# A change to a kernel

A Trainium2 kernel in raw Bass. Each change is traced through the code before it is run; then its result is given, and at the end why.

## The inputs

The reference program's inputs, by name, type and shape:

~~~text
L0_attn_x: float32 [4, 2048, 256]
L0_attn_w_qkv: float32 [768, 256]
L0_attn_w_out: float32 [256, 256]
L0_ffn_w_router: float32 [8, 256]
L0_ffn_w_gate: float32 [512, 256]
L0_ffn_w_down: float32 [8, 256, 512]
L0_c: float32 [4, 256]
L0_wmod: float32 [256, 1536]
~~~

## The kernel

This version passes the check below. Parts that the changes do not touch are left out, as marked.

~~~python
from contextlib import ExitStack
import concourse.bass as bass
from concourse import mybir
F32 = mybir.dt.float32
BF16 = mybir.dt.bfloat16
F32R = mybir.dt.float32r
I32 = mybir.dt.int32
ALU = mybir.AluOpType
ACT = mybir.ActivationFunctionType
AX_X = mybir.AxisListType.X
P = 128
D = 256
DC = D // P
# ... lines 14 to 16 left out
VW = 32
CH = P // 2
# ... lines 19 to 26 left out
GW = GT * P
# ... lines 28 to 43 left out
def adaln_block(nc, x, wqkv, wo, wr, wg, wd, c, wmod, out, xe, mod_rows):
    with ExitStack() as ctx:
# ... lines 46 to 49 left out
        def sem(name):
            return ctx.enter_context(nc.semaphore(name))
        X = sb("X", [P, TILES, D])
        QT = sb("QT", [P, 2, DC, GW])
        QM = sb("QM", [P, 2, 2, DC, P])
        KT = sb("KT", [P, 2, DC, GW])
# ... lines 56 to 62 left out
        Sbd = sb("Sbd", [P, 4, DC, 2, VW])
        Snew = sb("Snew", [P, 2, DC * 2, SW])
        OTs = sb("OTs", [P, 2, DC, 2, CH])
# ... lines 66 to 81 left out
        tri64 = sb("tri64", [P, CH])
        before = sb("before", [P, P], BF16)
# ... lines 84 to 100 left out
        st2 = sb("st2", [P, GT, 6])
        mv2 = sb("mv2", [P, GT, 2])
        vp2 = sb("vp2", [P, GT])
        rs2 = sb("rs2", [P, GT])
        nm2 = sb("nm2", [P, GT])
        nb2 = sb("nb2", [P, GT])
        den = sb("den", [P, H])
        rden = sb("rden", [P, H])
        lg = sb("lg", [P, GT, E])
        lmax = sb("lmax", [P, GT])
        lp = sb("lp", [P, GT, E])
        lp2 = sb("lp2", [P, GT, E])
        cand = sb("cand", [P, GT, E])
        rk = sb("rk", [P, 2, GT])
        oh = sb("oh", [P, 2, GT, E])
        m2 = sb("m2", [P, GT])
        masks = sb("masks", [P, GT + 2, E], BF16)
        mask, macc = masks[:, 1:GT + 1, :], [masks[:, 0, :], masks[:, GT + 1, :]]
        drop = sb("drop", [P, GT, E])
        pbase = sb("pbase", [P, GT, E])
        pick = sb("pick", [P, 2, GT, E])
        slot = sb("slot", [P, 2, GT])
        sloti = sb("sloti", [P, 2, 2, GT], I32)
        keep = sb("keep", [P, 2, GT])
        ee = sb("ee", [P, GT, E])
        e12 = sb("e12", [P, 2, GT])
        esum = sb("esum", [P, GT])
        gk = sb("gk", [P, 2, GT])
        with ExitStack() as attention:
            Sm = attention.enter_context(nc.sbuf_tensor("Sm", [P, 2, H, P], F32))
        QS = sb("QS", [P, 2, FC, BW], F32R)
        KS = sb("KS", [P, 2, DC, BW], F32R)
        VS = sb("VS", [P, 2, DC, BW], F32R)
        w_d_lo = sb("w_d_lo", [P, FC, D], F32R)
        Smf = Sm[:].rearrange("p a h i -> p (a h i)")
        def Smh(tp):
            return Sm[:, tp].rearrange("p h i -> p (h i)")[:, 0:H * CH].rearrange("p (r m i) -> p r m i", r=4, i=CH)
        w_ogs = [w_og[:], Smf[:, H * CH:H * CH + DC * D].rearrange("p (c n) -> p c n", c=DC)]
        tmp, sgn = (KT[0:BATCH, 1, i, :].rearrange("p (k d) -> p k d", k=2) for i in range(2))
        wmod_sb = Smf[:, 0:DC * 6 * D].rearrange("p (a n) -> p a n", a=DC)
        KTf = KT[:].rearrange("p a c n -> p (a c n)")
        QTf = QT[:].rearrange("p a c n -> p (a c n)")
        EXf = EX[:].rearrange("p a n -> p (a n)")
        Hf = Hrow[:].rearrange("p a t r -> p (a t r)")
        w_qkv_raw = Hf[:, 0:DC * 3 * D].rearrange("p (c n) -> p c n", c=DC)
        mod12 = Hf[0:BATCH, 2048:2048 + 4 * D].rearrange("p (k d) -> p k d", k=4)
        w_g_raw = h2T[:]
        hT_raw = Smf[:, 3 * DC * GW:4 * DC * GW].rearrange("p (c n) -> p c n", c=DC)
        VAf = VA[:].rearrange("p a t h w -> p (a t h w)")
        hid_raw = [VAf[:, i * 1024:(i + 1) * 1024].rearrange("p (f n) -> p f n", f=FC) for i in range(2)]
        qs_flat = QS[:].rearrange("p a f n -> p (a f n)")
        wq_flat = w_qkv[:].rearrange("p k c n -> p (k c n)")
        hid = [[a[:, k * 1024:(k + 1) * 1024].rearrange("p (f n) -> p f n", f=FC) for k in range(2)]
               for a in (qs_flat, hT[:].rearrange("p a c n -> p (a c n)"))]
        WD_raw = [N1[:], h2T[:].rearrange("p c n -> p (c n)").rearrange("p (f n) -> p f n", f=FC)]
        WD = [[wq_flat[:, k * 1024:(k + 1) * 1024].rearrange("p (f n) -> p f n", f=FC) for k in range(2)],
              [wq_flat[:, 2048:3072].rearrange("p (f n) -> p f n", f=FC), w_d_lo[:]]]
        Xr = [Hrow[:, i // 2, (i % 2) * 2:(i % 2) * 2 + 2, :] for i in range(4)]
        Xr.append(QTf[:, 0:2 * ROW].rearrange("p (a r) -> p a r", a=2))
        XT = [a.rearrange("p (k c n) -> p k c n", k=2, c=DC)
              for a in (KS[:].rearrange("p k c n -> p (k c n)"), VS[:].rearrange("p k c n -> p (k c n)"))]
        Ys = [EXf[:, i * 512:(i + 1) * 512].rearrange("p (a n) -> p a n", a=2) for i in range(2)]
        bs = [VAf[:, 2048 + i * 16:2064 + i * 16] for i in range(2)]
        desti = [sb(f"desti{i}", [P, 2], I32) for i in range(2)]
        PJ0 = ps("PJ0")
        PM = ctx.enter_context(nc.psum_tensor("PM", [P, 2, 512], F32))
        PJ, MD = [PJ0[:], PM[:, 0, :]], PM[:, 1, :]
# ... lines 168 to 174 stand in the diff
        pos_pj = PJ[1][:, 0:GT * E].rearrange("p (t e) -> p t e", t=GT)
        last_lg = KR[:, 0:GT * 32].rearrange("p (t w) -> p t w", t=GT)
        last_pos = KR[:, 256:256 + GT * E].rearrange("p (t e) -> p t e", t=GT)
        def pos_of(g):
            return last_pos if g == GROUPS - 1 else pos_pj if g == GROUPS - 2 else pos_sb
        x_in = [sem("x_in0"), sem("x_in1")]
        w_in = sem("w_in")
        wq_in = sem("wq_in")
        wm_in = [sem("wm_in_sa_ca"), sem("wm_in_rest")]
        c_in = sem("c_in")
        init_out = sem("init_out")
        fills = sem("fills")
        consts = sem("consts")
        wipe = sem("wipe")
        ones_set = sem("ones_set")
        c_silu = sem("c_silu")
        mod_mm = sem("mod_mm")
        mod_ev = sem("mod_ev")
        mb_ev = sem("mb_ev")
        gate_fix = sem("gate_fix")
        gb_in = [sem("gb_in0"), sem("gb_in1")]
        mb_in = sem("mb_in")
        dve_setup = sem("dve_setup")
        bn1 = sem("bn1")
        ag1 = sem("ag1")
        vpe1 = sem("vpe1")
        pow1 = sem("pow1")
        rstd1 = sem("rstd1")
        n1_ready = sem("n1_ready")
        pj_full = sem("pj_full")
        pj_read = sem("pj_read")
        phi_done = sem("phi_done")
        w_hi = sem("w_hi")
        w_lo = sem("w_lo")
        h_raw = sem("h_raw")
# ... lines 210 to 215 stand in the diff
        ak_done = sem("ak_done")
        state_full = sem("state_full")
        state_read = sem("state_read")
        sbd_half = sem("sbd_half")
        sbd_done = sem("sbd_done")
        av_done = sem("av_done")
        ot_done = sem("ot_done")
        on_full = sem("on_full")
        den_done = sem("den_done")
        rden_done = sem("rden_done")
        an_done = sem("an_done")
        op_full = sem("op_full")
        w_og_done = sem("w_og_done")
        x1_done = sem("x1_done")
        bn2 = sem("bn2")
        ag2 = sem("ag2")
        vpe2 = sem("vpe2")
        pow2 = sem("pow2")
        rstd2 = sem("rstd2")
        n2_ready = sem("n2_ready")
        h2_scaled = sem("h2_scaled")
        h2_done = sem("h2_done")
        h2t_full = sem("h2t_full")
        h2t_done = sem("h2t_done")
        back_full = sem("back_full")
        rows_out = sem("rows_out")
        wr_zero = sem("wr_zero")
        lgt_full = sem("lgt_full")
        lgt_done = sem("lgt_done")
        lg_full = sem("lg_full")
        taken = sem("taken")
        route = sem("route")
        gexp = sem("gexp")
        numbered = sem("numbered")
        col2_full = sem("col2_full")
        col2_done = sem("col2_done")
        pos_full = sem("pos_full")
        breath = sem("breath")
        rested = sem("rested")
        sent = [sem("sent0"), sem("sent1")]
        rows_in = [sem(f"rows_in{i}") for i in range(BS)]
        wd_in = [sem("wd_in0"), sem("wd_in1")]
        xt_full = sem("xt_full")
        xt_hi = sem("xt_hi")
        xt_lo = sem("xt_lo")
        wd_hi = sem("wd_hi")
        wd_lo = sem("wd_lo")
        gate_full = sem("gate_full")
        silu_done = sem("silu_done")
        hid_hi = sem("hid_hi")
        hid_lo = sem("hid_lo")
        y_full = sem("y_full")
        meta = sem("meta")
        ys_done = sem("ys_done")
        y_sent = [sem("y_sent0"), sem("y_sent1")]
        stored = sem("stored")
        N_CONST = 13
        block = ctx.enter_context(nc.Block())
        def at_least(eng, s, n):
            if not (isinstance(n, int) and n <= 0):
                eng.wait_ge(s, n)
        def run_slots(slot, early=None):
            for n in range(-8, TILES + 10):
                slot(n // 8, n % 8, n)
                if early and n < 8:
                    early(n + 8)
        def tile_ok(n):
            return 0 <= n < TILES
# ... lines 284 to 294 left out
        def part(k):
            return slice(CH * k, CH * k + CH)
# ... lines 297 to 361 left out
        def _(pool):
# ... lines 363 to 370 left out
            pool.memset(Sbd[:], 0.0).then_inc(consts, 1)
# ... lines 372 to 396 left out
            def slot_(it, j, n):
                T = it * 8 + j
                G = it * 2 + j // 4
                gn, q, gp, tp = n // 4, j % 4, (j // 4) % 2, j % 2
# ... lines 401 to 416 left out
                def modulate():
                    hp = 1 - gp
# ... lines 419 to 421 left out
                    if gn >= 3 and q == 2:
                        pool.wait_ge(sent[hp], 128 * ((it - 1) if gp == 0 else it))
# ... lines 424 to 439 left out
                def send_row(t, k, par=1 - gp):
# ... lines 441 to 443 left out
                paced = tile_ok(n) and group_ok(gn - 3)
# ... lines 445 to 448 left out
                def last_deviations(t0, t1, part):
                    ts = slice(t0, t1)
                    pool.wait_ge(vpe2, GROUPS - 1 + part)
                    pool.tensor_tensor(rs2[:, ts], vp2[:, ts], mhalf[:, ts], ALU.pow).then_inc(pow2, 1)
                    pool.wait_ge(pow2, GROUPS - 1 + part)
                    pool.tensor_tensor(nb2[:, ts], nm2[:, ts], rs2[:, ts], ALU.mult).then_inc(rstd2, 1)
                if n == TILES - 1:
                    pool.wait_ge(sc_full, TILES)
# ... lines 457 to 488 left out
                if paced and q == 1:
                    pool.wait_ge(sc_full, T + 1)
# ... lines 491 to 498 left out
                if paced and q == 2:
                    pool.wait_ge(sc_full, T + 1)
# ... lines 501 to 511 left out
                if n == 0 or (tile_ok(n) and n % TPB == TPB - 2 and n // TPB + 1 < BATCH):
# ... lines 513 to 559 left out
        def _(act):
# ... lines 561 to 592 left out
            def stage1_qk(G, m, npar, n_next):
# ... lines 594 to 599 left out
                dst = KT if m < 2 else QT
# ... lines 601 to 621 left out
            def rows_kept(g, half):
                late = g - GROUPS + 2
                act.wait_ge(sent[g % 2], 128 * (GROUPS // 2 - 1))
                act.wait_ge(back_full, 2 * late + half + 1)
                act.activation(Hrow[:, g % 2, 2 * half:2 * half + 2, 0:D],
                               PJ[half * late][:].rearrange("p (t d) -> p t d", t=2), ACT.Copy).then_inc(rows_out, 1)
# ... lines 628 to 635 left out
            def last_group():
# ... lines 637 to 646 left out
                for half in range(2):
                    rows_kept(GROUPS - 1, half)
# ... lines 649 to 662 left out
            def next_tile_queries(n):
                q1, g1 = (n + 1) % 4, (n + 1) // 4
                act.wait_ge(phi_done, 4 * g1 + 4)
                if n >= 1:
                    act.wait_ge(sc_full, n)
                for odd in range(2):
                    act.activation(QM[:, (n + 1) % 2, odd], QT[:, g1 % 2, :, q1 * P:(q1 + 1) * P], ACT.Copy,
                                   scale=parity[:, odd:odd + 1]).then_inc(q_masked, 1)
            def columns_and_keys(n):
                c0, c1 = (0 if tile_ok(n - 1) else D), (2 * D if tile_ok(n + 1) else D)
                act.wait_ge(ak_full, n + 2)
                at_least(act, op_full, n - 1)
                at_least(act, state_full, n + 1 if tile_ok(n) else n)
# ... lines 676 to 684 left out
            def slot_(it, j, n):
                T, G = n, n // 4
                gn, q, gp = n // 4, n % 4, (n // 4) % 2
                npar, nx = 1 - gp, n // 4 + 1
# ... lines 689 to 723 left out
                if tile_ok(n) and tile_ok(n + 1) and q == 0:
                    next_tile_queries(n)
                if tile_ok(n):
                    act.wait_ge(av_done, T + 1)
                    at_least(act, on_full, T)
                    act.activation(OTs[:].rearrange("p b c k i -> p k b c i"), OB, ACT.Copy
# ... lines 730 to 738 left out
                if tile_ok(n) and tile_ok(n + 1) and q != 0:
# ... lines 740 to 772 left out
                if n >= 2:
                    act.wait_ge(gate_full, 2 * (S - 1))
                act.activation(XT[s % 2][:, 0].rearrange("p c n -> p (c n)"), PJ[s % 2][:],
                               ACT.Copy).then_inc(xt_hi, 1)
            def down_hi(ep, k, n):
                act.wait_ge(wd_in[k], 16 * (ep + 1))
                if n >= 1:
                    act.wait_ge(y_full, 2 * (ep * 2 + k - 1) * BS)
                act.activation(WD[k][0], WD_raw[k], ACT.Copy).then_inc(wd_hi, 1)
            def step_b(ep, s, n, last):
                if not (last and s >= 2 * BS - 2):
                    slots_hi(*((ep, s + 2) if s + 2 < 2 * BS else (ep + 1, s + 2 - 2 * BS)), n + 2)
                if not (last and s == 2 * BS - 1):
                    e1, s1 = (ep, s + 1) if s + 1 < 2 * BS else (ep + 1, 0)
                    hidden(e1, s1, n + 1)
                if s % BS == 1 and not (last and s >= BS):
                    down_hi(*((ep, 1, n // 10) if s < BS else (ep + 1, 0, 1)))
            down_hi(0, 0, 0)
            for s in range(2):
                slots_hi(0, s, s)
            hidden(0, 0, 0)
            for s in range(2 * BS):
                step_b(0, s, s, False)
            with act.Fori(1, E // 2 - 1) as ep:
                for s in range(2 * BS):
                    step_b(ep, s, 10, False)
            for s in range(2 * BS):
                step_b(E // 2 - 1, s, 10, True)
        @block.vector
        def _(dve):
            dve.memset(VA[:], 1.0).then_inc(dve_setup, 1)
            dve.wait_ge(ones_set, 1)
            def early(j):
                if j == 2:
                    dve.wait_ge(consts, N_CONST)
                    dve.tensor_reduce(parity[:, 0:1], pairmask[:], AX_X, ALU.add).then_inc(gate_fix, 1)
                    dve.wait_ge(gate_fix, 1)
                    dve.tensor_scalar(parity[:, 1:2], parity[:, 0:1], -1.0, 1.0, ALU.mult, ALU.add).then_inc(dve_setup, 1)
                    dve.wait_ge(dve_setup, 2)
                    for cc in range(DC):
                        dve.tensor_copy(headmask[:, 2 * cc:2 * cc + 2, :],
                                        parity[:].unsqueeze(2).to_broadcast([P, 2, SW])).then_inc(dve_setup, 1)
                    dve.scalar_tensor_tensor(tri64[:], tri[:, 0:CH], tri[:, CH - 1:CH], tri[:, CH:P], ALU.subtract,
                                             ALU.add).then_inc(dve_setup, 1)
                    dve.wait_ge(wq_in, 16)
                    dve.wait_ge(rstd1, 1)
                    dve.tensor_copy(w_qkv[:, 0], w_qkv_raw).then_inc(w_hi, 1)
                    dve.wait_ge(w_hi, 1)
                    dve.tensor_tensor(w_qkv[:, 1], w_qkv_raw, w_qkv[:, 0].bitcast(F32), ALU.subtract).then_inc(w_lo, 1)
                if j == 4:
                    for cidx in range(DC):
                        dve.wait_ge(h_hi, cidx + 1)
                        dve.tensor_tensor(hT[:, 1, cidx, :], hT_raw[:, cidx, :], hT[:, 0, cidx, :].bitcast(F32),
                                          ALU.subtract).then_inc(h_lo, 1)
                    dve.wait_ge(mod_mm, 3)
                    dve.tensor_copy(mod12[:, 0:2, :], OBm).then_inc(gate_fix, 1)
                    dve.tensor_scalar(mod12[:, 2, :], SBm[:, 0, :], 1.0, None, ALU.add)
                    dve.tensor_copy(mod12[:, 3, :], SBm[:, 1, :]).then_inc(gate_fix, 1)
                    dve.wait_ge(gate_fix, 3)
                    gate = mod12[:, 0:4:3, :]
                    dve.scalar_tensor_tensor(tmp, gate, -1.0, gate, ALU.mult, ALU.max)
                    dve.tensor_scalar(sgn, gate, 0.0, 2.0, ALU.is_ge, ALU.mult).then_inc(gate_fix, 1)
                    dve.wait_ge(gate_fix, 4)
                    dve.tensor_scalar(tmp, tmp, 0.25, None, ALU.max).then_inc(mb_ev, 1)
                    dve.wait_ge(mb_ev, 1)
                    dve.scalar_tensor_tensor(gate, sgn, -1.0, tmp, ALU.add, ALU.mult).then_inc(gate_fix, 1)
                if j == 10:
                    dve.wait_ge(w_hi, 2)
                    dve.tensor_tensor(w_g[:, 1], w_g_raw, w_g[:, 0].bitcast(F32), ALU.subtract).then_inc(w_lo, 1)
            OBm, SBm = (a[0:BATCH, :].rearrange("p (k d) -> p k d", k=2) for a in SC)
            def masked_scores(T):
                dve.wait_ge(sc_full, T + 1)
                at_least(dve, av_done, T - 1)
                if T == 0:
                    dve.wait_ge(dve_setup, 5)
                for b in range(2):
                    dve.tensor_tensor(Smh(T % 2)[:, 2 * b:2 * b + 2],
                                      SCW[:, 2 * b:2 * b + 2, 0:2 * P].rearrange("p r (m i) -> p r m i", i=CH),
                                      tri64[:].unsqueeze(1).unsqueeze(1).to_broadcast([P, 2, 4, CH]),
                                      ALU.mult).then_inc(sm_done, 1)
            def normalise_heads(T, first, second):
                on = MD.rearrange("p (h w) -> p h w", h=H)
                dve.wait_ge(on_full, T + 1)
                dve.tensor_scalar(den[:].unsqueeze(2), on[:, :, DH:DH + 1], DEN_EPS, None, ALU.max).then_inc(den_done, 1)
                first()
                dve.wait_ge(den_done, T + 1)
                dve.reciprocal(rden[:], den[:]).then_inc(rden_done, 1)
                second()
                dve.wait_ge(rden_done, T + 1)
                at_least(dve, ak_full, T + 1)
                dve.tensor_tensor(An[:], on[:, :, 0:DH], rden[:].unsqueeze(2).to_broadcast([P, H, DH]),
                                  ALU.mult).then_inc(an_done, 1)
            def state_at(m):
                return Sbd[:, m % 4].rearrange("p c s w -> p (c s) w")[:, :, 0:SW]
            def state(n, first, second):
                t = n + 1
                dve.wait_ge(state_full, t + 1)
                if t == 0:
                    dve.wait_ge(dve_setup, 4)
                at_least(dve, sbd_half, t)
                at_least(dve, sbd_done, t)
                dve.tensor_tensor(Snew[:], PM[:, :, 0:DC * 2 * SW].rearrange("p k (h w) -> p k h w", h=DC * 2),
                                  headmask[:].unsqueeze(1).to_broadcast([P, 2, DC * 2, SW]), ALU.mult
                                  ).then_inc(state_read, 1)
                first()
                dve.wait_ge(state_read, t + 1)
                dve.tensor_tensor(state_at(2 * t + 1), state_at(2 * t), Snew[:, 0], ALU.add).then_inc(sbd_half, 1)
                second()
                dve.wait_ge(sbd_half, t + 1)
                if (t + 1) % TPB == 0:
                    dve.memset(state_at(2 * t + 2), 0.0).then_inc(sbd_done, 1)
                else:
                    dve.tensor_tensor(state_at(2 * t + 2), state_at(2 * t + 1), Snew[:, 1], ALU.add).then_inc(sbd_done, 1)
            def phi(G, m, npar):
                N = G + 1
                dst = (KT if m < 2 else QT)[:, npar, m % 2, :]
                dve.wait_ge(pj_read, 6 * N + m + 1)
                dve.scalar_tensor_tensor(dst, dst, 1.0, EX[:, m % 2, :], ALU.add, ALU.min).then_inc(phi_done, 1)
            one_each = e12[:, 0, :].unsqueeze(2)
            def ln_tail(st, mv, vp, nm, s_ag, s_vp, count):
                for t in range(GT):
                    dve.bn_aggr(mv[:, t, :], st[:, t, :]).then_inc(s_ag, 1)
                dve.wait_ge(s_ag, 4 * count)
                dve.scalar_tensor_tensor(nm[:].unsqueeze(2), mv[:, :, 0:1], -1.0, one_each, ALU.mult, ALU.mult)
                dve.scalar_tensor_tensor(vp[:].unsqueeze(2), mv[:, :, 1:2], LN_EPS, one_each, ALU.add, ALU.mult
                                         ).then_inc(s_vp, 1)
            def ln1_stats(G, gp):
                L = G + 2
                dve.wait_ge(x_in[gp], 16 * (L // 2 + 1))
                for t in range(GT):
                    dve.bn_stats(st1[:, t, :], X[:, L * GT + t, :]).then_inc(bn1, 1)
            revb = rev[:].unsqueeze(1).to_broadcast([P, GT, E])
            def wide(a):
                return a.unsqueeze(2).to_broadcast([P, GT, E])
            def done(ins):
                ins.then_inc(route, 1)
            def choose(g, k):
                of = lg[:]
                if k > 0:
                    dve.wait_ge(route, NR * g + k)
                elif g == GROUPS - 1:
                    dve.wait_ge(lgt_full, GROUPS)
                else:
                    dve.wait_ge(taken, g + 1)
                if g == GROUPS - 1:
                    of = last_lg[:, :, 0:E]
                if k == 0:
# ... lines 920 to 994 left out
            def last_deviations(t0, t1, part, between):
# ... lines 996 to 1014 left out
            def slot_(it, j, n):
                T, G = n, n // 4
                gn, q, gp = n // 4, n % 4, (n // 4) % 2
                npar = 1 - gp
# ... lines 1019 to 1036 left out
                if tile_ok(n):
# ... lines 1038 to 1047 left out
                if q == 0 and group_ok(gn + 2) and gn >= 1:
                    ln1_stats(G, gp)
# ... lines 1050 to 1052 left out
                if n >= -1 and tile_ok(n + 1):
# ... lines 1054 to 1057 left out
                if tile_ok(n - 1):
# ... lines 1059 to 1064 left out
                if tile_ok(n):
# ... lines 1066 to 1069 left out
                if tile_ok(n - 1) and n != TILES - 1:
# ... lines 1071 to 1074 left out
                if q == 0 and group_ok(gn + 2) and gn < 1:
                    ln1_stats(G, gp)
# ... lines 1077 to 1096 left out
            def slot_meta(ep, s, n):
                S, par = ep * (2 * BS) + s, s % 2
                t = bs[par]
                first, other, wa, wb, w = (t[:, 2 * i:2 * i + 2].unsqueeze(2) for i in range(5))
# ... lines 1101 to 1106 left out
                dve.tensor_copy(desti[par][:].unsqueeze(2), row[:, :, D + 2:D + 3]).then_inc(meta, 1)
                dve.wait_ge(meta, 5 * S + 1)
                dve.tensor_scalar(other, first, -1.0, 1.0, ALU.mult, ALU.add).then_inc(meta, 1)
                dve.tensor_tensor(wa, row[:, :, D:D + 1], first, ALU.mult)
                dve.wait_ge(meta, 5 * S + 3)
                dve.tensor_tensor(wb, row[:, :, D + 1:D + 2], other, ALU.mult).then_inc(meta, 1)
                dve.wait_ge(meta, 5 * S + 4)
                dve.tensor_tensor(w, wa, wb, ALU.add).then_inc(meta, 1)
            def weighted_rows(ep, s):
                S, par = ep * (2 * BS) + s, s % 2
                dve.wait_ge(meta, 5 * S + 5)
                for a in range(2):
                    dve.wait_ge(y_full, 2 * S + 1 + a)
                    dve.scalar_tensor_tensor(Ys[par][:, a, :], ((MA, KR), (MD, SB))[par][a][:, 0:D],
                                             bs[par][:, 8 + a:9 + a], Xr[s % BS][:, a, D + 4:ROW],
                                             ALU.mult, ALU.mult).then_inc(ys_done, 1)
            def step_b(ep, s, n, last):
                if not (last and s + 2 >= 2 * BS):
                    slots_lo(ep * (2 * BS) + s + 2, s % 2)
                slot_meta(ep, s, n)
                if not (last and s + 1 >= 2 * BS):
                    hidden_lo(ep * (2 * BS) + s + 1, (s + 1) % 2)
                weighted_rows(ep, s)
            slots_lo(0, 0)
            slots_lo(1, 1)
            hidden_lo(0, 0)
            for s in range(2 * BS):
                step_b(0, s, s, False)
            with dve.Fori(1, E // 2 - 1) as ep:
                for s in range(2 * BS):
                    step_b(ep, s, 10, False)
            for s in range(2 * BS):
                step_b(E // 2 - 1, s, 10, True)
        @block.tensor
        def _(pe):
            mm = pe.matmul
            def spin(bank, count):
                for i in range(count):
                    pe.transpose(bank[:, (i % 4) * P:(i % 4 + 1) * P], ident[:], ident[:])
            pe.wait_ge(c_silu, 1)
            pe.wait_ge(wm_in[0], 16)
            for m in range(2 * DC):
                for k in range(DC):
                    last = mm(MA[:, m * BATCH:(m + 1) * BATCH], wmod_sb[:, k, m * P:(m + 1) * P], cS[:, k, 0:BATCH],
                              start=(k == 0), stop=(k == DC - 1))
            last.then_inc(mod_mm, 1)
            pe.wait_ge(dve_setup, 1)
            pe.wait_ge(consts, N_CONST)
            def modulation(hh):
                if hh == 0:
                    pe.wait_ge(wm_in[1], 16)
                for k in range(DC):
                    last = mm(SC[hh][0:BATCH, :], cS[:, k, :], wmod_sb[:, k, (2 + 2 * hh) * D:(4 + 2 * hh) * D],
                              start=(k == 0), stop=(k == DC - 1))
                last.then_inc(mod_mm, 1)
            def early(j):
                if j == 4:
                    modulation(0)
                    modulation(1)
                if j == 7:
                    pe.wait_ge(w_in, 48)
            def scores(T):
                q, gp = T % 4, (T // 4) % 2
                if T == 0:
                    pe.wait_ge(gate_fix, 3)
                pe.wait_ge(q_masked, 2 * T + 2)
                at_least(pe, ot_done, T)
                for cc in range(DC):
                    for k in range(2):
                        for r in range(4):
                            rows = slice(32 * r, 32 * r + 32)
# ... lines 1178 to 1184 stand in the diff
                    pe.wait_ge(an_done, n)
                    a = An[:].rearrange("p h e -> p (h e)")
                    for cc in range(DC):
                        last = pe.transpose(MD[:, cc * P:(cc + 1) * P], a[:, cc * P:(cc + 1) * P], ident[:])
                if tile_ok(n + 1):
                    t = n + 1
                    pe.wait_ge(phi_done, 4 * (t // 4) + 2)
                    at_least(pe, ak_done, n + 1)
                    for cc in range(DC):
                        last = pe.transpose(MD[:, D + cc * P:D + (cc + 1) * P],
                                            KT[:, (t // 4) % 2, cc, (t % 4) * P:(t % 4 + 1) * P], ident[:])
                last.then_inc(ak_full, 1)
# ... lines 1197 to 1215 stand in the diff
                            for a in range(4):
                                r, s = 2 * b + a // 2, a % 2
                                last = mm(OB[32 * a:32 * a + SW, k, b, cc, :], VA[part(k), gp, q, head(cc, r, s), :],
                                          Smh(T % 2)[part(k), r, 2 * cc + s, :], start=False, stop=True,
                                          skip_group_check=True)
                last.then_inc(av_done, 1)
            def add_to_state(n, g, routed, step):
                t = n + 1
                q, gp = t % 4, (t // 4) % 2
                pe.wait_ge(ak_done, n + 2)
                if q % 2 == 0:
                    pe.wait_ge(pj_read, 6 * (t // 4) + 5 + q // 2)
                N = n // 4 + 1
                if n >= 0:
                    if n % 4 == 0:
                        pe.wait_ge(pj_read, 6 * (n // 4) + 6)
                    elif group_ok(N):
                        if n % 4 == 1:
                            pe.wait_ge(h_raw, 2 * N + 2)
                        else:
                            pe.wait_ge(pj_read, 6 * N + 2 * (n % 4) - 2)
                    if routed and step == "columns":
                        pe.wait_ge(h2t_done, 2 * g + 2)
                    if routed and step in ("first", "pick"):
                        pe.wait_ge(taken, g + 1)
                    if n == TILES - 2:
                        pe.wait_ge(h2t_done, 2 * (GROUPS - 2) + 2)
                else:
                    pe.wait_ge(pj_read, 4)
                for cc in range(DC):
                    for k in range(2):
                        for r in range(4):
                            h = head(cc, r, 0)
                            last = mm(PM[32 * r:32 * r + 32, k, cc * 2 * SW:(cc + 1) * 2 * SW],
                                      Kn[part(k), cc * P + 32 * r:cc * P + 32 * r + 32],
                                      VA[part(k), gp, q, h:h + 2, :].rearrange("p s w -> p (s w)"),
                                      start=True, stop=True, skip_group_check=True)
                last.then_inc(state_full, 1)
            def head_rows(T):
                pe.wait_ge(ot_done, T + 1)
                pe.wait_ge(state_read, min(T + 2, TILES))
                g, step = routing(T)
                if group_ok(g) and step == "columns":
                    pe.wait_ge(lgt_done, g + 1)
                for i in range(4):
                    cc, b = i // 2, i % 2
                    last = pe.transpose(MD[:, i * P:(i + 1) * P], OTs[:, b, cc].rearrange("p k i -> p (k i)"), ident[:])
                last.then_inc(on_full, 1)
            def out_product(T):
                if T % TPB == 0:
                    pe.wait_ge(w_og_done, T // TPB + 1)
                pe.wait_ge(ak_done, T + 3)
                at_least(pe, x1_done, T)
                g, step = routing(T + 1)
                if group_ok(g) and step == "place" and g < GROUPS - 2:
                    pe.wait_ge(route, NR * g + 15)
                for cc in range(DC):
                    last = mm(SB[:, 0:D], ATs[:, cc, :], w_ogs[T // TPB % 2][:, cc, :], start=(cc == 0), stop=(cc == DC - 1))
                last.then_inc(op_full, 1)
            def stage1_transposes(G, gn, cidx):
                N = G + 1
                if cidx == 0:
                    pe.wait_ge(n1_ready, 4 * N + 4)
                    at_least(pe, pj_read, 6 * N)
                    if group_ok(gn - 2):
                        pe.wait_ge(h2t_done, 2 * (G - 2) + 2)
                    if G >= 0:
# ... lines 1283 to 1286 left out
            def stage1_qk(G, m):
# ... lines 1288 to 1295 left out
                for i, (hp, wp) in enumerate(SPLIT):
                    for cc in range(DC):
                        if m == 0 and hp == 1:
                            pe.wait_ge(h_lo, 2 * N + cc + 1)
                        last = mm(PJ[m % 2][:], w_qkv[:, wp, cc, (m + 2) % 4 * P:((m + 2) % 4 + 1) * P], hT[:, hp, cc, :],
                                  start=(cc + i == 0), stop=(cc == DC - 1 and i == len(SPLIT) - 1))
                last.then_inc(pj_full, 1)
            def stage1_v(G, u):
                N = G + 1
                pe.wait_ge(pj_read, 6 * N + 3 + u)
                for t in range(2):
                    for cc in range(DC):
                        for i, (hp, wp) in enumerate(SPLIT):
                            last = mm(PJ[u][:, t * D:(t + 1) * D],
# ... lines 1310 to 1339 left out
            def logits(g):
                pe.wait_ge(state_read, TILES if g == GROUPS - 2 else 4 * g + 10)
                pe.wait_ge(h2t_done, 2 * g + 2)
                for cc in range(DC):
                    for t in range(GT):
                        last = mm(lgt_of(g)[32 * t:32 * t + 32, :], w_r[:, cc, :], h2T[:, cc, t * P:(t + 1) * P],
                                  start=(cc == 0), stop=(cc == DC - 1), skip_group_check=True)
                last.then_inc(lgt_full, 1)
            def logit_rows(g, gn):
                pe.wait_ge(lgt_done, g + 1)
                if group_ok(gn + 1):
                    pe.wait_ge(h_raw, 2 * (gn + 1) + 1)
                pe.transpose(PJ[1][:, P:2 * P], lgT[:], ident[:]).then_inc(lg_full, 1)
            def rows_back(g, half):
                late = g - GROUPS + 2
                pe.wait_ge(h2t_done, 2 * g + 2 + 2 * late)
                if late == 0:
                    at_least(pe, rows_out, half)
                for t in (2 * half, 2 * half + 1):
                    for cc in range(DC):
                        last = pe.transpose(PJ[half * late][:, (t % 2) * D + cc * P:(t % 2) * D + (cc + 1) * P],
                                            h2T[:, cc, t * P:(t + 1) * P], ident[:])
                last.then_inc(back_full, 1)
            def last_columns(t0, t1):
                pe.wait_ge(n2_ready, 4 * (GROUPS - 1) + t1)
                pe.wait_ge(rows_out, 2)
                pe.wait_ge(route, NR * (GROUPS - 2) + 15)
                for cc in range(DC):
                    for t in range(t0, t1):
                        last = pe.transpose(PJ[cc][:, t * P:(t + 1) * P], N1[:, t, cc * P:(cc + 1) * P], ident[:])
                    last.then_inc(h2t_full, 1)
            def last_logits(t0, t1):
                pe.wait_ge(ot_done, TILES)
                pe.wait_ge(h2t_done, 2 * GROUPS + (0 if t0 == 0 else 2))
                for t in range(t0, t1):
                    for cc in range(DC):
                        last = mm(last_lg[:, t, :], h2T[:, cc, t * P:(t + 1) * P], w_r[:, cc, :],
                                  start=(cc == 0), stop=(cc == DC - 1), skip_group_check=True)
                if t1 == GT:
                    last.then_inc(lgt_full, 1)
            def last_group():
                spin(SC[0], 7)
                columns_and_keys(TILES)
                spin(SC[0], 2)
                out_product(TILES - 1)
                last_columns(0, GT - 1)
                spin(SC[0], 5)
                last_logits(0, GT - 1)
                last_columns(GT - 1, GT)
                spin(SC[0], 4)
                last_logits(GT - 1, GT)
                for half in range(2):
                    rows_back(GROUPS - 1, half)
                spin(SC[0], 6)
                positions(GROUPS - 1, GROUPS)
            def positions(g, gn):
                pe.wait_ge(route, NR * g + 13)
                if g < GROUPS - 2:
                    pe.wait_ge(x1_done, 4 * gn + (3 if g < GROUPS - 3 else 2) - 1)
                elif g == GROUPS - 2:
                    pe.wait_ge(taken, g + 1)
                all_ = pos_of(g)
                mm(all_, before[:], mask, start=True, stop=True, skip_group_check=True)
                for t in range(GT - 1):
                    mm(all_[:, t + 1:GT, :], ones[:], mask[:, t:t + 1, :].to_broadcast([P, GT - 1 - t, E]),
                       start=False, stop=True, skip_group_check=True)
                mm(all_, ones[:], macc[g % 2].unsqueeze(1).to_broadcast([P, GT, E]), start=False, stop=True,
                   skip_group_check=True).then_inc(pos_full, 1)
            def slot_(it, j, n):
                G, gn, q = n // 4, n // 4, n % 4
                stage1 = group_ok(gn + 1)
                g, step = routing(n)
                routed = group_ok(g)
                if n >= TILES:
# ... lines 1414 to 1421 stand in the diff
                    columns_and_keys(n)
                if n == TILES - 3:
                    second_columns()
                if routed and step == "columns":
                    h2_transposes(g, gn)
                if stage1:
                    if q == 1:
                        stage1_qk(G, 0)
                    elif q == 2:
                        stage1_qk(G, 2)
                    elif q == 3:
                        stage1_v(G, 0)
                if routed and step == "place":
                    positions(g, gn)
                if n == TILES - 2:
# ... lines 1437 to 1444 stand in the diff
                    from_tile(n)
                if routed and step == "columns":
                    logits(g)
                if n == -1:
                    scores(0)
                if stage1 and q == 0:
                    stage1_transposes(G, gn, 0)
                    stage1_transposes(G, gn, 1)
                if tile_ok(n - 1):
                    out_product(n - 1)
                if tile_ok(n):
                    head_rows(n)
                if stage1 and q > 0 and n >= -1:
                    pe.wait_ge(state_read, n + 2)
                if stage1:
                    if q == 1:
                        if group_ok(gn - 2):
                            pe.wait_ge(taken, G - 2 + 1)
                        stage1_qk(G, 1)
                    elif q == 2:
                        stage1_qk(G, 3)
                    elif q == 3:
                        stage1_v(G, 1)
                if n == TILES - 2:
                    logits(GROUPS - 2)
                if n == TILES - 1:
                    positions(GROUPS - 2, GROUPS)
                    rows_back(GROUPS - 2, 1)
            run_slots(slot_, early)
            pe.wait_ge(route, NR * GROUPS)
            pe.wait_ge(w_lo, 2)
            pe.wait_ge(sbd_done, TILES)
            pe.wait_ge(rested, GROUPS)
            spin(SB, 100)
            def slot_columns(ep, s, n):
                S, par = ep * (2 * BS) + s, s % 2
                pe.wait_ge(rows_in[s % BS], 16 * (ep * 2 + s // BS + 1))
                if n >= 2:
                    pe.wait_ge(xt_lo, S - 1)
                for cc in range(DC):
                    for a in range(2):
                        last = pe.transpose(PJ[par][:, cc * BW + a * P:cc * BW + (a + 1) * P],
                                            Xr[s % BS][:, a, cc * P:(cc + 1) * P], ident[:])
                last.then_inc(xt_full, 1)
            def gate(ep, s, n):
                S, par = ep * (2 * BS) + s, s % 2
                pe.wait_ge(xt_lo, S + 1)
                for hh in range(2):
                    if n >= 1:
                        pe.wait_ge(silu_done, 2 * (S - 1) + hh + 1)
                    for f in (2 * hh, 2 * hh + 1):
                        for cc in range(DC):
                            for i, (wp, xp) in enumerate(SPLIT):
                                last = mm(SC[hh][:, (f % 2) * BW:(f % 2 + 1) * BW],
                                          w_g[:, wp, cc, f * P:(f + 1) * P], XT[par][:, xp, cc, :],
                                          start=(cc + i == 0), stop=(cc == DC - 1 and i == len(SPLIT) - 1))
                    last.then_inc(gate_full, 1)
            def down(ep, s, n):
                S, par, k = ep * (2 * BS) + s, s % 2, s // BS
                if n >= 2:
                    pe.wait_ge(ys_done, 2 * (S - 1))
                pe.wait_ge(hid_lo, 2 * S + 2)
                if s % BS == 0:
                    pe.wait_ge(wd_lo, ep * 2 + k + 1)
                for a in range(2):
                    for f in range(FC):
                        for i, (hp, wp) in enumerate(SPLIT):
                            last = mm(((MA, KR), (MD, SB))[par][a][:, 0:D], hid[par][hp][:, f, a * P:(a + 1) * P],
# ... lines 1513 to 1515 left out
            def step_b(ep, s, n, last):
                for ahead, part in ((2, slot_columns), (1, gate)):
                    if not (last and s + ahead >= 2 * BS):
                        part(*((ep, s + ahead) if s + ahead < 2 * BS else (ep + 1, s + ahead - 2 * BS)), n + ahead)
# ... lines 1520 to 1556 left out
~~~

## The check

Each version is built for the chip and then run in the instruction-level simulator with its race detector on. The run must end, and the outputs must be finite and agree with the reference within bounds. A version can fail by a data race, a semaphore race, a deadlock, NaN or inf, wrong values, a read of memory that it has not written, or a refusal by the build. The simulator fills memory that was never written with NaN and refuses most reads of bytes that still belong to an earlier tile. The race detector takes semaphore waits and drains, with what follows from them, as order. Queue order serves between TensorE's matmuls and transposes, except in the row-tile case below; on another engine it does not order a compute instruction's write after an earlier compute instruction's read, whatever the distance. It also counts as data races, when nothing orders them, two engines on one PSUM bank and 32-partition quadrant, reads included; two matmuls from different row tiles of one tiling mode into one bank and quadrant; and two Pool instructions in which different Q7 cores both read or both write the same 16 partitions, the cores being counted from each operand's start partition. A wait on an engine's compute instruction covers its earlier compute instructions. Most reads of SBUF or PSUM bytes last written under another tensor's name are refused, padding included.

## Change 1, to the kernel above

~~~diff
--- before.py
+++ after.py
@@ -168,7 +168,7 @@
         SCW = ctx.enter_context(nc.psum_tensor("SCW", [P, 4, 512], F32))
         SC = [SCW[:, k, :] for k in range(2)]
         KR, MA = SCW[:, 2, :], SCW[:, 3, :]
-        OB = SCW[:, :, 0:DC * CH].rearrange("p (k b) (c i) -> p k b c i", k=2, c=DC)
+        OB = SCW[:, :, 2 * P:2 * P + DC * CH].rearrange("p (b k) (c i) -> p k b c i", k=2, c=DC)
         SB = ps("SB")
         lg_ps = PJ[1][:, P:2 * P].rearrange("p (t w) -> p t w", t=GT)
         pos_sb = SB[:, 2 * P:2 * P + GT * E].rearrange("p (t e) -> p t e", t=GT)
@@ -210,6 +210,7 @@
         h_hi = sem("h_hi")
         h_lo = sem("h_lo")
         q_masked = sem("q_masked")
+        scores_run = sem("scores_run")
         sc_full = sem("sc_full")
         sm_done = sem("sm_done")
         ak_full = sem("ak_full")
@@ -1178,7 +1179,7 @@
                             last = mm(SCW[part(k), r, cc * P:(cc + 1) * P],
                                       KT[rows, gp, cc, q * P + CH * k:q * P + CH * k + CH],
                                       QM[rows, T % 2, :, cc, part(k)], start=True, stop=True, skip_group_check=True)
-                last.then_inc(sc_full, 1)
+                last.then_inc(scores_run, 1)
             def columns_and_keys(n):
                 at_least(pe, state_read, n + 1 if tile_ok(n) else n)
                 if tile_ok(n - 1):
@@ -1197,19 +1198,23 @@
             def from_state(T):
                 q, gp = T % 4, (T // 4) % 2
                 pe.wait_ge(sbd_done, T + 1)
-                for k in range(2):
-                    pe.wait_ge(sm_done, 2 * T + k + 1)
+                for other in range(2):
+                    if other:
+                        pe.wait_ge(scores_run, T + 1)
                     for cc in range(DC):
                         for r in range(4):
                             rows, half = slice(32 * r, 32 * r + 32), slice(64 * (r % 2), 64 * (r % 2) + 64)
-                            mm(OB[half, k, r // 2, cc, :],
-                               Sbd[rows, (2 * T + k) % 4, cc, :, :].rearrange("p s w -> p (s w)"),
-                               QT[rows, gp, cc, q * P + CH * k:q * P + CH * k + CH], start=(cc == 0), stop=False,
-                               skip_group_check=True)
+                            k = (r + other) % 2
+                            last = mm(OB[half, k, r // 2, cc, :],
+                                      Sbd[rows, (2 * T + k) % 4, cc, :, :].rearrange("p s w -> p (s w)"),
+                                      QT[rows, gp, cc, q * P + CH * k:q * P + CH * k + CH], start=(cc == 0), stop=False,
+                                      skip_group_check=True)
+                last.then_inc(sc_full, 1)
             def from_tile(T):
                 q, gp = T % 4, (T // 4) % 2
                 if q % 2 == 0:
                     pe.wait_ge(pj_read, 6 * (T // 4) + 5 + q // 2)
+                pe.wait_ge(sm_done, 2 * T + 2)
                 for cc in range(DC):
                     for b in range(2):
                         for k in range(2):
@@ -1414,8 +1419,10 @@
                     if n == TILES:
                         last_group()
                     return
-                if tile_ok(n) and n > 0:
-                    scores(n)
+                if tile_ok(n):
+                    if n > 0:
+                        scores(n)
+                    from_state(n)
                 if routed and step in ("first", "pick"):
                     logit_rows(g, gn)
                 if n >= -1:
@@ -1437,8 +1444,6 @@
                     h2_transposes(GROUPS - 2, gn)
                 if n == TILES - 1:
                     rows_back(GROUPS - 2, 0)
-                if tile_ok(n):
-                    from_state(n)
                 if n >= -1 and tile_ok(n + 1):
                     add_to_state(n, g, routed, step)
                 if tile_ok(n):
~~~

### Trace

1. The hunks in order.
 - `OB` moves from columns 0:128 to 256:384 of the four SCW banks; its bank index goes from 2k+b to 2b+k.
 - New semaphore `scores_run`.
 - `scores` increments `scores_run` instead of `sc_full`.
 - `from_state` loses its `sm_done` waits, runs in two passes `other` with k=(r+other)%2, waits `scores_run` before the second pass, and increments `sc_full` at its end.
 - `from_tile` gains `pe.wait_ge(sm_done, 2 * T + 2)`.
 - `from_state(n)` moves to the head of the slot, after `scores(n)`.
 - Its old place before `add_to_state` is removed.

2. Do the new columns fit and stay clear of the scores? `SCW[part(k), r, cc * P:(cc + 1) * P]` covers columns 0:256 of bank r. OB holds c·64+i at 256..383, below 512. The DVE reads only `0:2 * P`. The bytes are disjoint, so `from_state` may write before the scores are masked. Each OB output is 64 contiguous fp32 inside one bank.

3. Do the ends of OB agree? In `from_state` the index is (half of r%2, k, r//2, cc). In `from_tile`, r=2b+a//2 and s=a%2, writing quadrant a of (k, b, cc). Quadrant a=2(r%2)+s lies in half r%2, with r//2=b, so it accumulates on its own state product. ACT reads the same view, `p k b c i`, against OTs in that order. The source steps are k 512, b 1024, c 64, i 1. The move is invisible to values.

4. Can row tiles meet in a bank? Row tile r is rows 32r; both scores and state products are 32 rows by 64 output columns, one tiling mode. Scores of row tile r write bank r, both halves.
 - Pass 0: k=r%2, so the bank is 2(r//2)+r%2=r. r=0..3 give banks 0,1,2,3. The same row tile wrote the scores there, and queue order serves.
 - Pass 1: r=0 gives bank 1, r=1 bank 0, r=2 bank 3, r=3 bank 2. Row tile 1's scores covered bank 1's lower half, so r=0 needs them finished; `pe.wait_ge(scores_run, T + 1)` closes that.
 - Pass 0 against pass 1, which no wait separates: bank 1 has r=1 on partitions 64..127 in pass 0 and r=0 on 0..63 in pass 1. Bank 0 has r=0 on 0..63 and r=1 on 64..127. Banks 2 and 3 repeat this. The quadrants differ, and the check counts different row tiles only in one bank and quadrant.

5. Does a start flag erase a partial sum? Per the PSUM page, a first matmul clears the bits of the whole bank on the quadrants written, data untouched. Each (bank, half) belongs to one (r, other) pair: cc=0 with start clears and writes 256..319; cc=1 without start finds clear bits and overwrites 320..383. The scores' own starts all precede: by same-row-tile order in pass 0, by the wait in pass 1. Their data in 0:256 survives. `from_tile` has start=False and adds where bits are set. No scores matmul falls between, since `scores(n+1)` comes in the next slot; `scores(0)` is in slot -1, before slot 0's `from_state(0)`.

6. Does the DVE's read of the scores collide with PE writes? `masked_scores` waits `sc_full` T+1, now on the last state matmul, and a wait covers earlier instructions on that engine. The next SCW writer is `from_tile`, behind `sm_done` 2T+2, which is both of the DVE's reads. Of the work now placed between, `logit_rows` in PJ[1], `columns_and_keys` in MD, stage 1 in PJ, `positions` in SB and `rows_back` in PJ use other banks. The output of `h2_transposes` is left out; no verdict rests on it. In the old order it already ran while the DVE could be reading these banks.

7. Is the next tile's overwrite safe? `scores(T)` waits `ot_done` T, meaning ACT has read tile T-1's OB after `av_done`. This also orders scores after `from_tile(T-1)`, whose row tiles k write banks 2b+k, disjoint by k. `from_tile(T)` follows `from_state(T)` through `sm_done` → `sc_full`, so the change of tile size is ordered too.

8. Are Sbd and QT ready and held? `sbd_done` T+1 comes from state t=T, which writes slots 2T+1 and 2T+2. Slot 2T was written by t=T-1, or by the pool memset at T=0, under `consts`. State t=T+1 overwrites slot 2T+4≡2T, but waits `state_full` T+2, incremented by `add_to_state(T)`, later on PE than `from_state(T)`. QT comes through `q_masked` 2T+2, whose ACT work waits `phi_done`. Reads only move earlier, so an overwrite guard by a later PE increment still holds.

9. Does the moved wait make a cycle? At T=0, `sbd_done` 1 needs DVE `state(-1)`, which needs `add_to_state(-1)` from PE slot -1. At T=9 it needs `state(8)` and `add_to_state(8)` in slot 8; at TILES-1, slot TILES-2. All are earlier on PE than the waiter. Formerly `columns_and_keys(n)` waited `state_read` n+1 early in the slot, and `sbd_done` n+1 follows that on the DVE after `first()` and `second()`. Could those callbacks need slot n's `logit_rows` or `columns_and_keys`? Their call lines 1054 to 1057 are left out. The printed `phi` needs `pj_read` from stage-1 work; PE's second half of slot n-1 asks only `state_read` n+1, met before `first()`. No printed edge closes a cycle.

10. Do the other waiters on `sc_full` still finish? ACT `next_tile_queries(n)` waits count n, that is `from_state(n-1)`, needing `state(n-2)` and ACT's keys for slot n-2: earlier. DVE `masked_scores(n)` needs its own `state(n-1)`, taking the printed T=n in slot n: earlier in its program. Pool waits T+1 in slot T, which now also needs the DVE's slot T-1 state; no printed line makes that state wait on pool slot T. Counts stay one per tile, so thresholds match. Both semaphores are incremented by PE alone.

11. Did removing `sm_done` ahead of `add_to_state(n)` lose an order? It writes PM only. DVE's state read of PM is covered by `state_read` n+1, its MD read by `an_done` n, both waited in `columns_and_keys(n)`; ACT's by `ak_done` n+2 and `pj_read`; routing reads by `taken` and `h2t_done`. Neither Sm nor SCW is touched. Everything after `from_tile` regains `sm_done`.

12. Do the ends reuse SCW safely? `modulation` in SC[0:2] is read before `gate_fix` 3, awaited by `scores(0)`. The final `spin(SC[0], 7)` and `last_pos` at KR column 256 come after `head_rows(TILES-1)`, which waits `ot_done` TILES, so OB is finished there.

13. Weighing: the riskiest access is the second pass, where row tile r enters a bank that its neighbour's scores filled; `scores_run` closes it, and the opposite halves close the rest. What remains is the earlier `sbd_done` wait against callbacks whose calls are left out. The forecast is a pass.

Verdict before the run: it passes the check (chance of passing: 87 in 100).

### Result

The version passed the check. It also gave the right result on a Trainium2 chip.

## Why change 1 passed

A near version failed with a data race:

~~~text
PsumBankConflict: PSUM bank conflict (core 0): PE WRITE(SCW) and the earlier PE WRITE(SCW) both use PSUM bank 3, partitions 64-95, and nothing orders them: the earlier instruction is PE instruction #87 and engine PE is only synchronized with PE instructions through #74. PSUM collision: two Tensor Engine matmuls from different row tiles (stationary operands at SBUF partitions 0 and 32, tiling mode 32x64) write the same PSUM bank quadrant (partitions 64-127 and 64-127) without ordering. The PE array runs different row tiles of one tiling mode concurrently; on trn2 this is NRT error 1004 (PSUM_COLLISION) at 4 or more fp32 columns per matmul and silently wrong sums at 1-2 columns.
[cut]
~~~

From that version to this one (the hunks that bear on the fault; one other is left out):

~~~diff
--- before.py
+++ after.py
@@ -169,5 +169,5 @@
         SC = [SCW[:, k, :] for k in range(2)]
         KR, MA = SCW[:, 2, :], SCW[:, 3, :]
-        OB = SCW[:, :, 2 * P:2 * P + DC * CH].rearrange("p (k b) (c i) -> p k b c i", k=2, c=DC)
+        OB = SCW[:, :, 2 * P:2 * P + DC * CH].rearrange("p (b k) (c i) -> p k b c i", k=2, c=DC)
         SB = ps("SB")
         lg_ps = PJ[1][:, P:2 * P].rearrange("p (t w) -> p t w", t=GT)
@@ -211,4 +211,5 @@
         h_lo = sem("h_lo")
         q_masked = sem("q_masked")
+        scores_run = sem("scores_run")
         sc_full = sem("sc_full")
         sm_done = sem("sm_done")
@@ -1176,7 +1177,8 @@
                         for r in range(4):
                             rows = slice(32 * r, 32 * r + 32)
-                            mm(SCW[part(k), r, cc * P:(cc + 1) * P],
-                               KT[rows, gp, cc, q * P + CH * k:q * P + CH * k + CH],
-                               QM[rows, T % 2, :, cc, part(k)], start=True, stop=True, skip_group_check=True)
+                            last = mm(SCW[part(k), r, cc * P:(cc + 1) * P],
+                                      KT[rows, gp, cc, q * P + CH * k:q * P + CH * k + CH],
+                                      QM[rows, T % 2, :, cc, part(k)], start=True, stop=True, skip_group_check=True)
+                last.then_inc(scores_run, 1)
             def columns_and_keys(n):
                 at_least(pe, state_read, n + 1 if tile_ok(n) else n)
@@ -1197,13 +1199,16 @@
                 q, gp = T % 4, (T // 4) % 2
                 pe.wait_ge(sbd_done, T + 1)
-                for k in range(2):
+                for other in range(2):
+                    if other:
+                        pe.wait_ge(scores_run, T + 1)
                     for cc in range(DC):
                         for r in range(4):
                             rows, half = slice(32 * r, 32 * r + 32), slice(64 * (r % 2), 64 * (r % 2) + 64)
+                            k = (r + other) % 2
                             last = mm(OB[half, k, r // 2, cc, :],
                                       Sbd[rows, (2 * T + k) % 4, cc, :, :].rearrange("p s w -> p (s w)"),
                                       QT[rows, gp, cc, q * P + CH * k:q * P + CH * k + CH], start=(cc == 0), stop=False,
                                       skip_group_check=True)
-                    last.then_inc(sc_full, 1)
+                last.then_inc(sc_full, 1)
             def from_tile(T):
                 q, gp = T % 4, (T // 4) % 2
~~~

The easy place to break was `from_state` following `scores` with no `sm_done` wait between. Scores of row tile r fill SCW index r, both halves, so a state product from another row tile in that index needs an order.

The near version had `"p (k b) (c i) -> p k b c i"`, index 2k + r//2, and no `scores_run`. At k=0, r=1 it wrote index 0, partitions 64-127, where row tile 0 had written scores. The message reports this: stationary operands at partitions 0 and 32, both on 64-127. It does not name the pair; likely it is the r=0, k=1 scores and that state product. Its bank 3 is likely SCW index 0, after `PJ0` and the two banks of `PM`; the size of `PJ0` is left out.

This version uses `"p (b k) (c i) -> p k b c i"`, index 2(r//2)+k, with `k = (r + other) % 2`. The first pass lands on index r, the row tile's own, where queue order serves. The second lands on 1, 0, 3, 2, behind `pe.wait_ge(scores_run, T + 1)`. The passes share an index only in opposite halves.

The rule comes from the stated check, the message and the Trainium skill's PSUM page. The near version was not run on a chip.

The trace in hindsight. Step 4 decided it: it derived indices 0,1,2,3 and then 1,0,3,2 and named the wait needed for the second pass. That is the hazard the near version met. Recounted, one clause is false: step 9 says that PE's second half of slot n-1 asks only `state_read` n+1, but the printed lines there also wait on `taken` at q == 1, and `head_rows` and `out_product` wait on `ot_done`, `ak_done` and `x1_done`. The run shows that these waits close no cycle either.

Step 9 rested on left-out lines, the callbacks passed to `state`; the result shows that they close no cycle in the tested run. Step 6 left the output of `h2_transposes` open; the simulator reported no conflict there. The right result on the chip supports steps 3 and 5, on the layout and the written bits, for that run.

To carry over. When a wait between matmuls from different row tiles of one tiling mode is dropped, tabulate row tile, bank and partition half for both groups; in one bank and quadrant queue order serves only where the row tile is the same, and every other shared bank and quadrant needs a wait or an explicit drain.
